# A change to a kernel

A Trainium2 kernel in raw Bass. Each change is traced through the code before it is run; then its result is given, and at the end why.

## The inputs

The reference program's inputs, by name, type and shape:

~~~text
x: float32 [64, 32, 256]
itok_B_0_7: int32 [64]
fside_8xS_0: float32 [8, 32]
itok_B_0_15: int32 [64]
L0_cond_weights: float32 [8, 32, 32]
L0_ffn_U: float32 [8, 256, 64]
L0_ffn_V: float32 [8, 64, 256]
L0_ffn_W1: float32 [256, 256]
L0_ffn_b1: float32 [256]
L0_ffn_W2: float32 [256, 8]
L0_ffn_b2: float32 [8]
L1_cond_W: float32 [16, 256, 256]
L1_cond_b: float32 [16, 256]
L1_ffn_gate_w: float32 [64, 256]
L1_ffn_w_gate: float32 [64, 176, 256]
L1_ffn_w_up: float32 [64, 176, 256]
L1_ffn_w_down: float32 [64, 256, 176]
L1_ffn_sh_gate: float32 [352, 256]
L1_ffn_sh_up: float32 [352, 256]
L1_ffn_sh_down: float32 [256, 352]
~~~

## The kernel

This version passes the check below. Parts that the changes do not touch are left out, as marked.

~~~python
from contextlib import ExitStack
import concourse.bass as bass
from concourse import mybir
F32 = mybir.dt.float32
BF16 = mybir.dt.bfloat16
I32 = mybir.dt.int32
U32 = mybir.dt.uint32
ALU = mybir.AluOpType
ACT = mybir.ActivationFunctionType
AX = mybir.AxisListType
P = 128
B, S, D = 64, 32, 256
N = B * S
NS0, NS1 = 8, 16
K0, R0 = 8, 64
E, TOPK, F, FS = 64, 6, 176, 352
CAP = 2 * ((N * TOPK + E - 1) // E)
DC = D // P
G = 4
GT = N // G
TG = GT // P
TT = N // P
BG = B // G
BT = P // S
KR = K0 * R0
KC = KR // P
TJ = CAP // P
LROWS = P * E * TJ
FR, FT = P, F - P
CU = 64
WROW = DC * (FR + CU + FT + FR) + D
SCH = [(0, P), (P, P), (2 * P, FS - 2 * P)]
NW = 8
UE = 4
assert TJ * P == CAP and G * GT == N and BG % NW == 0
def program(nc, x, xT, idq0, idb0, idb1, w0, fs0, W1, b1, W2, b2, VT, UT, cW, cb, gT, wblk, wdt, sgu, sd, out):
    ctx = ExitStack()
    with ctx:
        def sb(name, shape, dt=F32):
            return ctx.enter_context(nc.sbuf_tensor(name, shape, dt))
        def sem(name):
            return ctx.enter_context(nc.semaphore(name))
        rows = nc.dram_tensor("token_rows", [N + P, D], F32).ap()
        table = nc.dram_tensor("slot_table", [LROWS, 2], I32).ap()
        acc = [nc.dram_tensor(f"acc{j}", [N + P, D], F32).ap() for j in range(TJ)]
        ident = sb("ident", [P, P])
        identb = sb("identb", [P, P], BF16)
        tri = sb("tri", [P, P], BF16)
        onesb = sb("onesb", [P, P], BF16)
# ... lines 50 to 84 left out
        base = sb("base", [P, TT, D])
# ... lines 86 to 99 left out
        cw_s = sb("cw_s", [P, NW, DC, D])
# ... lines 101 to 110 left out
        OH = sb("OH", [P, TOPK, TG * E])
        M = sb("M", [P, TG * E], BF16)
        mc = sb("mc", [P, TG + 1, E], BF16)
# ... lines 114 to 117 left out
        sli = sb("sli", [P, TOPK, TG], I32)
        pair = sb("pair", [P, TG, TOPK, 2], I32)
        sil = sb("sil", [P, len(SCH), GT])
        hs = sb("hs", [P, len(SCH), GT])
        lst = sb("lst", [P, E * TJ, 2], I32)
        wb = sb("wb", [P, 2, WROW])
        wt = sb("wt", [FT, 2, D])
        ids = sb("ids", [P, UE, TJ], I32)
        wcol = sb("wcol", [P, UE, TJ])
        xg = sb("xg", [P, 2, TJ, D])
        xgT = sb("xgT", [P, 2, DC, CAP])
        sg = sb("sg", [P, 2, CAP])
        hh = sb("hh", [P, 2, 2, CAP])
        yo = sb("yo", [P, 2, TJ, D])
        yin = [t[:, 0:TJ * TG * D].rearrange("p (j t d) -> p j t d", j=TJ, d=D)
               for t in (cT_all[:, :, :].rearrange("p k n -> p (k n)"), cw_s[:, :, :, :].rearrange("p s k n -> p (s k n)"))]
        bank = [ctx.enter_context(nc.psum_tensor(f"bank{i}", [P, 512], F32)) for i in range(8)]
        bankb = bank[1][:, :].bitcast(BF16)
        def gcol(b, k, lo, n):
            o = k * (FR + CU + FT + FR) + lo
            return wb[:, b, o:o + n]
        def g_first(b, k): return gcol(b, k, 0, FR)
        def rest(b, k): return gcol(b, k, FR, CU + FT)
        def u_first(b, k): return gcol(b, k, FR + CU + FT, FR)
        def down_first(b): return wb[:, b, WROW - D:WROW]
        s_tick = sem("tick")
        s_const = sem("consts_made")
# ... lines 145 to 191 left out
        s_v = sem("vector_chain")
        s_sh = sem("shared_in_psum")
        s_sil = sem("shared_silu_ready")
        s_hs = sem("shared_hidden_ready")
        s_sdp = sem("shared_down_in_psum")
        s_sb = sem("shared_added")
        s_lst = sem("slot_table_loaded")
        s_wb = [sem(f"expert_weights_loaded{i}") for i in range(2)]
        s_ids2 = sem("slot_ids_copied")
        s_xg = [sem(f"tokens_gathered{i}") for i in range(2)]
        s_xp = sem("tokensT_in_psum")
        s_xs = sem("tokensT_ready_scalar")
        s_xv = sem("tokensT_ready_vector")
        s_gu = sem("gate_up_in_psum")
        s_sg = sem("silu_ready")
        s_hh = sem("expert_hidden_ready")
        s_dp = sem("down_in_psum")
        s_ys = sem("rows_ready_scalar")
        s_yv = sem("rows_ready_vector")
        s_acc = [sem(f"rows_added{j}") for j in range(TJ)]
# ... lines 212 to 215 left out
        ACC0 = 16
        PV = 28
        @block.sync
        def _(sp):
# ... lines 220 to 234 left out
            sp.dma_start(gTs[:, :, :], gT.rearrange("(k p) n -> p k n", p=P)).then_inc(s_w, 16)
            def cond_weights(n, slot):
                which = sp.value_load(i_b1[0:1, bass.ds(n, 1)], min_val=0, max_val=NS1 - 1)
                sp.dma_start(cw_s[:, slot, :, :], cW[bass.ds(which, 1), :, :].rearrange("a (k p) n -> p (a k) n", p=P))\
                  .then_inc(s_cw[slot], 16)
# ... lines 240 to 246 left out
            sp.dma_start(table.rearrange("(p n) c -> p (n c)", p=P), linit[:, :, :].rearrange("p n c -> p (n c)")).then_inc(s_init, 16)
            sp.dma_start(rows[N:N + P, :], zrow[:, :]).then_inc(s_init, 16)
            def group(g, last):
                if not last:
                    sp.wait_ge(s_mix, 2 * g + 2)
                    sp.sem_inc(s_tick, 1)
                    sp.dma_start(x_g[:, :, :], x[bass.ds((g + 1) * GT, GT), :].rearrange("(t p) d -> p t d", p=P)).then_inc(s_x, 16)
                    sp.wait_ge(s_x1, 2 * g + 2)
                    sp.sem_inc(s_tick, 1)
                    sp.dma_start(xT_g[:, :, :], xT[:, bass.ds((g + 1) * GT, GT)].rearrange("(k p) n -> p k n", p=P)).then_inc(s_xT, 16)
                for m in range(BG - NW if last else BG):
                    sp.wait_ge(s_cwf, g * BG + m + 1)
# ... lines 259 to 261 left out
                sp.sem_inc(s_tick, 1)
                sp.dma_start(rows[bass.ds(g * GT, GT), :].rearrange("(t p) d -> p t d", p=P), ctok[:, :, :]).then_inc(s_rows, 16)
            with sp.Fori(0, G - 1) as g:
                group(g, False)
            group(G - 1, True)
            def weights(e, b):
                sp.dma_start(wb[:, b, :], wblk[bass.ds(e, 1), :, :].rearrange("a p n -> p (a n)")).then_inc(s_wb[b], 16)
                sp.dma_start(wt[:, b, :], wdt[bass.ds(e, 1), :, :].rearrange("a p n -> p (a n)")).then_inc(s_wb[b], 16)
            weights(0, 0)
            weights(1, 1)
            sp.wait_ge(s_scat, 16 * TOPK * TT)
            sp.dma_start(lst[:, :, :].rearrange("p n c -> p (n c)"), table.rearrange("(p n) c -> p (n c)", p=P)).then_inc(s_lst, 16)
            with sp.Fori(0, E // 2 - 1) as i:
                for b in range(2):
                    sp.wait_ge(s_dp, TJ * (2 * i + b + 1))
                    sp.sem_inc(s_tick, 1)
                    weights(2 * i + b + 2, b)
            for q in range(G):
                for j in range(TJ):
                    if q == 0:
                        sp.wait_ge(s_acc[j], ACC0 + 16 * E)
                if q >= 2:
                    sp.wait_ge(s_fin, q - 1)
                for j in range(TJ):
                    sp.dma_start(yin[q % 2][:, j, :, :], acc[j][q * GT:(q + 1) * GT, :].rearrange("(t p) d -> p t d", p=P)).then_inc(s_yin[q % 2], 16)
                if q >= 1:
                    sp.wait_ge(s_fin, q)
                    sp.dma_start(out[(q - 1) * GT:q * GT, :].rearrange("(t p) d -> p t d", p=P), base[:, (q - 1) * TG:q * TG, :]).then_inc(s_out, 16)
            sp.wait_ge(s_fin, G)
            sp.dma_start(out[(G - 1) * GT:G * GT, :].rearrange("(t p) d -> p t d", p=P), base[:, (G - 1) * TG:G * TG, :]).then_inc(s_out, 16)
            sp.wait_ge(s_out, 16 * G)
        @block.gpsimd
        def _(pool):
            pool.sem_inc(s_pf, 1)
            pool.memset(zrow[:, :], 0.0)
            pool.memset(linit[:, :, :], 0)
            pool.memset(ident[:, :], 0.0)
            pool.memset(tri[:, :], 1.0)
            pool.memset(sel[:, :], 1.0)
            pool.memset(onesb[:, :], 1.0)
            pool.memset(ones8[:, :], 1.0)
            pool.iota(e_off_i[:, :], [[TJ, E]], base=0, channel_multiplier=0)
            pool.iota(iota_i[:, :], [[1, E]], base=0, channel_multiplier=0)
            pool.iota(pcol_i[:, :], [[0, 1]], base=0, channel_multiplier=1)
            pool.iota(tokid[:, :], [[P, TT]], base=0, channel_multiplier=1).then_inc(s_const, 1)
            pool.wait_ge(s_const, 1)
            pool.affine_select(out=ident[:, :], in_=ident[:, :], compare_op=ALU.not_equal, fill=1.0, base=0,
                               pattern=[[-1, P]], channel_multiplier=1)
            pool.affine_select(out=tri[:, :], in_=tri[:, :], compare_op=ALU.is_gt, fill=0.0, base=0,
                               pattern=[[1, P]], channel_multiplier=-1).then_inc(s_const, 1)
            selv = sel[:, :].rearrange("p (k r) -> p k r", r=R0)
            pool.affine_select(out=selv, in_=selv, compare_op=ALU.is_ge, fill=0.0, base=0,
                               pattern=[[-3, K0], [0, R0]], channel_multiplier=1)
            pool.iota(linit[:, :, 0], [[0, E * TJ]], base=N, channel_multiplier=1).then_inc(s_const, 1)
            pool.wait_ge(s_const, 3)
            pool.affine_select(out=selv, in_=selv, compare_op=ALU.is_ge, fill=0.0, base=2,
                               pattern=[[3, K0], [0, R0]], channel_multiplier=-1)
            pool.tensor_copy(identb[:, :], ident[:, :]).then_inc(s_const, 1)
            for j in range(TJ):
                pool.dma_start(acc[j].rearrange("(p r) d -> p r d", p=P),
                               zrow[:, :].unsqueeze(1).to_broadcast([P, (N + P) // P, D])).then_inc(s_acc[j], 16)
            pool.wait_ge(s_init, 32)
            with pool.Fori(0, G) as g:
                pool.wait_ge(s_pair, g + 1)
                pool.sem_inc(s_tick, 1)
                for t in range(TG):
                    for k in range(TOPK):
                        pool.indirect_dma_start(table, bass.IndirectOffsetOnAxis(sli[:, k, t:t + 1], 0),
                                                pair[:, t, k, :], None, bounds_check=LROWS - 1, oob_is_err=False)\
                            .then_inc(s_scat, 16)
                pool.wait_ge(s_scat, (g + 1) * 16 * TOPK * TG)
                pool.sem_inc(s_pf, 1)
            def gathers(e, u):
                b = u % 2
                pool.tensor_copy(ids[:, u % UE, :], lst[:, bass.ds(e * TJ, TJ), 0]).then_inc(s_ids2, 1)
                pool.tensor_copy(wcol[:, u % UE, :], lst[:, bass.ds(e * TJ, TJ), 1].bitcast(F32)).then_inc(s_ids2, 1)
                pool.wait_ge(s_ids2, 2 * e + 2)
                pool.sem_inc(s_tick, 1)
                for j in range(TJ):
                    pool.indirect_dma_start(xg[:, b, j, :], None, rows, bass.IndirectOffsetOnAxis(ids[:, u % UE, j:j + 1], 0))\
                        .then_inc(s_xg[b], 16)
            def scatters(e, u):
                for j in range(TJ):
                    if j == 0:
                        pool.wait_ge(s_ys, e + 2)
                        pool.sem_inc(s_tick, 1)
                    else:
                        pool.wait_ge(s_yv, 2 * e + j + 2)
                    pool.wait_ge(s_acc[j], ACC0 + 16 * e)
                    pool.sem_inc(s_tick, 1)
                    pool.indirect_dma_start(acc[j], bass.IndirectOffsetOnAxis(ids[:, u % UE, j:j + 1], 0),
                                            yo[:, u % 2, j, :], None, compute_op=ALU.add).then_inc(s_acc[j], 16)
            pool.wait_ge(s_lst, 16)
            pool.wait_ge(s_rows, 16 * G)
            gathers(0, 0)
            def experts(e0, last):
                for u in range(UE):
                    e = e0 + u
                    if not (last and u == UE - 1):
                        pool.wait_ge(s_xp, 2 * e + 2)
                        pool.sem_inc(s_tick, 1)
                        gathers(e + 1, u + 1)
                    scatters(e, u)
            with pool.Fori(0, E // UE - 1) as i:
                experts(i * UE, False)
            experts(E - UE, True)
        @block.scalar
        def _(act):
            act.sem_inc(s_ys, 1)
            act.wait_ge(s_cbp, 1)
            act.activation(cbT[:, :, :].rearrange("p k b -> p (k b)"), bank[7][:, 0:DC * B], ACT.Copy).then_inc(s_cbT, 1)
            with act.Fori(0, G) as g:
                act.wait_ge(s_mix, 2 * g + 1)
                act.activation(h0T[:, 0, :], bank[0][:, :], ACT.Copy).then_inc(s_h0, 1)
                for c in range(DC):
                    act.wait_ge(s_hp, 2 * g + 1 + c)
                    act.activation(hT[:, c, :], bank[2 + c][:, :], ACT.Relu, bias=b1s[:, c:c + 1]).then_inc(s_h, 1)
                act.wait_ge(s_e, g + 1)
                act.activation(alp[:, :, :], lg[:, :, :], ACT.Exp).then_inc(s_eo, 1)
                act.wait_ge(s_aTp, g + 1)
                act.activation(alT[:, :], bankb[0:3 * K0, 0:GT], ACT.Copy).then_inc(s_aT, 1)
                for c in range(KC):
                    act.wait_ge(s_sp, KC * g + c + 1)
                    if c >= 2:
                        act.wait_ge(s_z, KC * g + c - 1)
                    act.activation(spread[:, c % 2, :], bank[2 + c % 2][:, :], ACT.Copy).then_inc(s_spr, 1)
                for h in range(2):
                    act.wait_ge(s_x1p, 2 * g + h + 1)
                    act.activation(base[:, bass.ds(g * TG + 2 * h, 2), :],
                                   bank[4 + h][:, :].rearrange("p (t d) -> p t d", d=D), ACT.Copy).then_inc(s_base, 1)
                act.wait_ge(s_c, 2 * g + 2)
                act.activation(cT_all[:, :, bass.ds(g * GT, GT)], cT[:, :, :], ACT.Copy).then_inc(s_call, 1)
                for h in range(2):
                    act.wait_ge(s_ctp, 2 * g + h + 1)
                    act.activation(ctok[:, 2 * h:2 * h + 2, :].rearrange("p t d -> p (t d)"), bank[h][:, :], ACT.Copy).then_inc(s_ct, 1)
                act.wait_ge(s_m8, g + 1)
                act.activation(Lm[:, :, :], Lm[:, :, :], ACT.Exp).then_inc(s_m8e, 1)
                act.activation(v8m[:, :, :], v8m[:, :, :], ACT.Exp).then_inc(s_m8e, 1)
                act.wait_ge(s_rows, 16 * g + 16)
            with act.Fori(0, G) as g:
                for c, (lo, n) in enumerate(SCH):
                    act.wait_ge(s_sh, len(SCH) * g + c + 1)
                    act.activation(sil[0:n, c, :], bank[2 * c][0:n, :], ACT.Silu).then_inc(s_sil, 1)
            def tokens(e, u):
                act.wait_ge(s_xp, 2 * e + 1)
                act.activation(xgT[:, u % 2, 0, :], bank[0][:, 0:CAP], ACT.Copy).then_inc(s_xs, 1)
            def expert(e, u, last):
                act.wait_ge(s_gu, 3 * e + 1)
                act.activation(sg[:, 0, :], bank[2][:, 0:CAP], ACT.Silu).then_inc(s_sg, 1)
                act.wait_ge(s_gu, 3 * e + 3)
                act.activation(sg[0:FT, 1, :], bank[4][0:FT, 0:CAP], ACT.Silu).then_inc(s_sg, 1)
                if not last:
                    tokens(e + 1, u + 1)
                act.wait_ge(s_ids2, 2 * e + 2)
                act.wait_ge(s_acc[0], ACC0 - 16 + 16 * e)
                act.wait_ge(s_dp, TJ * e + 1)
                act.activation(yo[:, u % 2, 0, :], bank[5][:, 0:D], ACT.Copy, scale=wcol[:, u % UE, 0:1]).then_inc(s_ys, 1)
            tokens(0, 0)
            with act.Fori(0, E // UE - 1) as i:
                for u in range(UE):
                    expert(i * UE + u, u, False)
            for u in range(UE):
                expert(E - UE + u, u, u == UE - 1)
        @block.vector
        def _(dve):
            v = nc.vector
            done = [0, 0]
            def link(ins, g=0):
                done[1] += 1
                ins.then_inc(s_v, 1)
                dve.wait_ge(s_v, g * PV + (done[0] + done[1]))
            dve.sem_inc(s_yv, 2)
            v.memset(mc[:, :, :], 0.0)
            v.memset(gath0[:, :, :], 0.0)
            v.memset(bd[:, :, :], 0.0)
            dve.wait_ge(s_const, 1)
            v.tensor_copy(iota64[:, :], iota_i[:, :])
            v.tensor_copy(e_off[:, :], e_off_i[:, :])
# ... lines 440 to 443 left out
            link(v.tensor_copy(f_b1[:, :], i_b1[:, :]))
            v.tensor_scalar(oh1[:, :], f_b1[:, :], pcol[0:NS1, 0:1], None, ALU.is_equal).then_inc(s_dve0, 1)
            link(v.tensor_scalar(f_b0[:, :], f_b0[:, :], pcol[0:NS0, 0:1], None, ALU.is_equal))
            dve.wait_ge(s_wall, 16 * (BT + 1))
# ... lines 448 to 459 left out
            with dve.Fori(0, G) as g:
# ... lines 461 to 467 left out
                v.tensor_tensor(lg[:, :, :], lg[:, :, :], lgm[:, :].unsqueeze(2).to_broadcast([P, TG, K0]),
                                ALU.subtract).then_inc(s_e, 1)
                dve.wait_ge(s_eo, g + 1)
                link(v.reduce_sum(lgm[:, :], alp[:, :, :], AX.X), g)
# ... lines 472 to 478 left out
                for c in range(KC):
                    dve.wait_ge(s_vx, KC * g + c + 1)
                    dve.wait_ge(s_spr, KC * g + c + 1)
                    v.tensor_tensor(z[:, c, :], spread[:, c % 2, :], bank[4 + c][:, :], ALU.mult).then_inc(s_z, 1)
                dve.wait_ge(s_xT, 16 * g + 16)
                for c in range(DC):
                    dve.wait_ge(s_up, DC * g + c + 1)
                    v.tensor_tensor(x1T[:, c, :], xT_g[:, c, :], bank[c][:, :], ALU.add).then_inc(s_x1, 1)
                dve.wait_ge(s_cbT, 1)
                dve.wait_ge(s_cwf, BG * g + BG)
                for c in range(DC):
                    v.tensor_tensor(cT[:, c, :].rearrange("p (b s) -> p b s", s=S),
                                    bank[6 + c][:, :].rearrange("p (b s) -> p b s", s=S),
                                    cbT[:, c, bass.ds(g * BG, BG)].unsqueeze(2).to_broadcast([P, BG, S]), ALU.add).then_inc(s_c, 1)
                dve.wait_ge(s_rp, g + 1)
                link(v.tensor_copy(Ls[:, :, :].rearrange("p t e -> p (t e)"), bank[2][:, 0:TG * E]), g)
# ... lines 495 to 498 left out
                v.tensor_tensor(Lm[:, :, :], Ls[:, :, :], v8[:, :, 0:1].to_broadcast([P, TG, E]), ALU.subtract)
                v.tensor_tensor(v8m[:, :, :], v8[:, :, :], v8[:, :, 0:1].to_broadcast([P, TG, 8]), ALU.subtract).then_inc(s_m8, 1)
                for t in range(TG):
                    last = v.max_index(i8[:, t, :], v8[:, t, :], Ls[:, t, :])
# ... lines 503 to 531 left out
                v.scalar_tensor_tensor(sc[:, :].rearrange("p (t e) -> p t e", e=E), bank[3][:, 0:TG * E].rearrange("p (t e) -> p t e", e=E),
                                       float(E * TJ), e_off[:, :].unsqueeze(1).to_broadcast([P, TG, E]), ALU.mult, ALU.add).then_inc(s_rkr, 1)
                dve.wait_ge(s_rkr, g + 1)
                link(v.tensor_tensor(sa[:, :], sa[:, :], sbb[:, :], ALU.add), g)
                link(v.tensor_tensor(sc[:, :], sc[:, :], sa[:, :], ALU.add), g)
                link(v.tensor_tensor(OH[:, :, :], OH[:, :, :], sc[:, :].unsqueeze(1).to_broadcast([P, TOPK, TG * E]), ALU.mult), g)
                link(v.reduce_sum(slf[:, :, :], OH[:, :, :].rearrange("p k (t e) -> p k t e", e=E), AX.X), g)
                v.tensor_copy(sli[:, :, :], slf[:, :, :]).then_inc(s_pair, 1)
                assert done[1] == PV, done
            dve.wait_ge(s_base, 2 * G)
            with dve.Fori(0, G) as g:
                for c, (lo, n) in enumerate(SCH):
                    dve.wait_ge(s_sil, len(SCH) * g + c + 1)
                    v.tensor_tensor(hs[0:n, c, :], sil[0:n, c, :], bank[2 * c + 1][0:n, :], ALU.mult).then_inc(s_hs, 1)
                for h in range(2):
                    dve.wait_ge(s_sdp, 2 * g + h + 1)
                    rows2 = base[:, bass.ds(g * TG + 2 * h, 2), :]
                    v.tensor_tensor(rows2, rows2, bank[6 + h][:, :].rearrange("p (t d) -> p t d", d=D), ALU.add).then_inc(s_sb, 1)
            def tokens(e, u):
                dve.wait_ge(s_xp, 2 * e + 2)
                v.tensor_copy(xgT[:, u % 2, 1, :], bank[1][:, 0:CAP]).then_inc(s_xv, 1)
            def expert(e, u, last):
                dve.wait_ge(s_sg, 2 * e + 1)
                dve.wait_ge(s_gu, 3 * e + 2)
                v.tensor_tensor(hh[:, u % 2, 0, :], sg[:, 0, :], bank[3][:, 0:CAP], ALU.mult).then_inc(s_hh, 1)
                dve.wait_ge(s_sg, 2 * e + 2)
                v.tensor_tensor(hh[0:FT, u % 2, 1, :], sg[0:FT, 1, :], bank[4][CU:CU + FT, 0:CAP], ALU.mult).then_inc(s_hh, 1)
                if not last:
                    tokens(e + 1, u + 1)
                dve.wait_ge(s_ids2, 2 * e + 2)
                for j in range(1, TJ):
                    dve.wait_ge(s_acc[j], ACC0 - 16 + 16 * e)
                    dve.wait_ge(s_dp, TJ * e + j + 1)
                    v.tensor_scalar(yo[:, u % 2, j, :], bank[5 + j][:, 0:D], wcol[:, u % UE, j:j + 1], None, ALU.mult).then_inc(s_yv, 1)
            tokens(0, 0)
            with dve.Fori(0, E // UE - 1) as i:
                for u in range(UE):
                    expert(i * UE + u, u, False)
            for u in range(UE):
                expert(E - UE + u, u, u == UE - 1)
            for q in range(G):
                dve.wait_ge(s_yin[q % 2], 16 * TJ * (q // 2 + 1))
# ... lines 574 to 581 left out
        def _(pe):
# ... lines 583 to 590 left out
            with pe.Fori(0, G) as g:
# ... lines 592 to 601 left out
                for o in range(DC):
                    for c in range(DC):
                        last = mm(bank[2 + o][:, :], W1s[:, c, o * P:(o + 1) * P], h0T[:, c, :], start=c == 0, stop=c == DC - 1)
                    last.then_inc(s_hp, 1)
                def vx(o):
                    for c in range(DC):
                        last = mm(bank[4 + o][:, :], VTs[:, c, o * P:(o + 1) * P], h0T[:, c, :], start=c == 0, stop=c == DC - 1)
                    last.then_inc(s_vx, 1)
# ... lines 610 to 623 left out
                for c in range(KC):
                    if c >= 2:
                        pe.wait_ge(s_spr, KC * g + c - 1)
                    mm(bank[2 + c % 2][:, :], sel[:, c * P:(c + 1) * P], alT[:, :], start=True, stop=True).then_inc(s_sp, 1)
                pe.wait_ge(s_z, KC * g + KC)
                for o in range(DC):
# ... lines 630 to 656 left out
                for t in range(TG):
                    mm(bank[3][:, t * E:(t + 1) * E], tri[:, :], M[:, t * E:(t + 1) * E], start=True, stop=False)
                    last = mm(bank[3][:, t * E:(t + 1) * E], onesb[:, :], mc[:, t, :], start=False, stop=True)
                last.then_inc(s_rk, 1)
                pe.wait_ge(s_ct, 2 * g + 2)
                pe.wait_ge(s_rkr, g + 1)
            pe.wait_ge(s_ws, 16 * (1 + len(SCH)))
            pe.wait_ge(s_call, G)
            with pe.Fori(0, G) as g:
                for s_, (lo, n) in enumerate(SCH):
                    for a in range(2):
                        for c in range(DC):
                            last = mm(bank[2 * s_ + a][0:n, :], sgus[:, c, a, lo:lo + n], cT_all[:, c, bass.ds(g * GT, GT)],
                                      start=c == 0, stop=c == DC - 1)
                    last.then_inc(s_sh, 1)
                pe.wait_ge(s_hs, len(SCH) * (g + 1))
                for t in range(TG):
                    for s_, (lo, n) in enumerate(SCH):
                        last = mm(bank[6 + t // 2][:, (t % 2) * D:(t % 2 + 1) * D], hs[0:n, s_, t * P:(t + 1) * P], sds[0:n, s_, :],
                                  start=s_ == 0, stop=s_ == len(SCH) - 1)
                    if t % 2:
                        last.then_inc(s_sdp, 1)
                pe.wait_ge(s_sb, 2 * g + 2)
            def run(e0, i2, last):
                for u in range(UE):
                    e = e0 + u
                    pe_expert(e, u, i2 + (u // 2 + 1), i2 + ((u + 1) // 2 + 1), last and u == UE - 1)
            def pe_expert(e, u, mine, nexts, last_one):
                b = u % 2
                pe.wait_ge(s_wb[b], 32 * mine)
                pe.wait_ge(s_xs, e + 1)
                pe.wait_ge(s_xv, e + 1)
                for o, w, n in ((2, g_first, FR), (3, u_first, FR), (4, rest, CU + FT)):
                    for c in range(DC):
                        last = mm(bank[o][0:n, 0:CAP], w(b, c), xgT[:, b, c, :], start=c == 0, stop=c == DC - 1)
                    last.then_inc(s_gu, 1)
                if not last_one:
                    pe_tokens(u + 1, nexts)
                pe.wait_ge(s_hh, 2 * e + 2)
                pe.wait_ge(s_ys, e + 1)
                pe.wait_ge(s_yv, 2 * e + 2)
                for j in range(TJ):
                    o = bank[5 + j][:, 0:D]
                    mm(o, hh[:, b, 0, j * P:(j + 1) * P], down_first(b), start=True, stop=False)
                    mm(o, hh[0:FT, b, 1, j * P:(j + 1) * P], wt[:, b, :], start=False, stop=True).then_inc(s_dp, 1)
            def pe_tokens(u, mine):
                b = u % 2
                pe.wait_ge(s_xg[b], 16 * TJ * mine)
                for c in range(DC):
                    for j in range(TJ):
                        last = tr(bank[c][:, j * P:(j + 1) * P], xg[:, b, j, c * P:(c + 1) * P], ident[:, :])
                    last.then_inc(s_xp, 1)
            pe_tokens(0, 1)
            with pe.Fori(0, E // UE - 1) as i:
                run(i * UE, i * (UE // 2), False)
            run(E - UE, (E - UE) // 2, True)
IN = ["x", "xT", "idq0", "idb0", "idb1", "w0", "fs0", "W1", "b1", "W2", "b2", "VT", "UT", "cW", "cb", "gT", "wblk", "wdt", "sgu", "sd"]
def kernel(x, itok_B_0_7, fside_8xS_0, itok_B_0_15, L0_cond_weights, L0_ffn_U, L0_ffn_V, L0_ffn_W1, L0_ffn_b1,
           L0_ffn_W2, L0_ffn_b2, L1_cond_W, L1_cond_b, L1_ffn_gate_w, L1_ffn_w_gate, L1_ffn_w_up, L1_ffn_w_down,
           L1_ffn_sh_gate, L1_ffn_sh_up, L1_ffn_sh_down):
    import numpy as np
    import concourse.bacc as bacc
    from concourse.bass_utils import run_bass_kernel_spmd
    x2 = np.asarray(x).reshape(N, D)
    ids0, ids1 = np.asarray(itok_B_0_7), np.asarray(itok_B_0_15)
    def packed(w_gate, w_up, w_down):
        g = np.asarray(w_gate).transpose(0, 2, 1).reshape(E, DC, P, F).transpose(0, 2, 1, 3)
        u = np.asarray(w_up).transpose(0, 2, 1).reshape(E, DC, P, F).transpose(0, 2, 1, 3)
        gap = np.zeros((E, P, DC, CU - FT), g.dtype)
        gu = np.concatenate([g, gap, u[..., FR:], u[..., :FR]], axis=3).reshape(E, P, WROW - D)
        d = np.asarray(w_down).transpose(0, 2, 1)
        return np.concatenate([gu, d[:, :FR]], axis=2), d[:, FR:]
    wblk, wdt = packed(L1_ffn_w_gate, L1_ffn_w_up, L1_ffn_w_down)
    arrays = {
        "x": x2, "xT": x2.T,
        "idq0": np.repeat(ids0.reshape(TT, BT).T, S, axis=0),
        "idb0": np.repeat(ids0.reshape(1, B), NS0, axis=0),
        "idb1": np.repeat(ids1.reshape(1, B), NS1, axis=0),
        "w0": L0_cond_weights, "fs0": fside_8xS_0,
        "W1": L0_ffn_W1, "b1": np.asarray(L0_ffn_b1).reshape(DC, P).T, "W2": L0_ffn_W2, "b2": L0_ffn_b2,
        "VT": np.asarray(L0_ffn_V).reshape(KR, D).T,
        "UT": np.asarray(L0_ffn_U).transpose(0, 2, 1).reshape(KR, D),
        "cW": L1_cond_W, "cb": L1_cond_b, "gT": np.asarray(L1_ffn_gate_w).T,
        "wblk": wblk, "wdt": wdt,
        "sgu": np.stack([np.asarray(L1_ffn_sh_gate).T, np.asarray(L1_ffn_sh_up).T], axis=1),
        "sd": np.asarray(L1_ffn_sh_down).T,
    }
    nc = bacc.Bacc("TRN2", target_bir_lowering=False, num_devices=1)
    aps = []
    for name in IN:
        a = np.ascontiguousarray(arrays[name])
        arrays[name] = a
        aps.append(nc.dram_tensor(f"in_{name}", a.shape, mybir.dt.from_np(a.dtype), kind="ExternalInput").ap())
    out = nc.dram_tensor("out_y", (N, D), F32, kind="ExternalOutput").ap()
    program(nc, *aps, out)
    r = run_bass_kernel_spmd(nc, [{f"in_{k}": a for k, a in arrays.items()}], core_ids=[0])
    return r.results[0]["out_y"].reshape(B, S, D)
~~~

## The check

Each version is built for the chip and then run in the instruction-level simulator with its race detector on. The run must end, and the outputs must be finite and agree with the reference within bounds. A version can fail by a data race, a semaphore race, a deadlock, NaN or inf, wrong values, a read of memory that it has not written, or a refusal by the build. The simulator fills memory that was never written with NaN and refuses most reads of bytes that still belong to an earlier tile. The race detector takes semaphore waits and drains, with what follows from them, as order. Queue order serves between TensorE's matmuls and transposes, except in the row-tile case below; on another engine it does not order a compute instruction's write after an earlier compute instruction's read, whatever the distance. It also counts as data races, when nothing orders them, two engines on one PSUM bank and 32-partition quadrant, reads included; two matmuls from different row tiles of one tiling mode into one bank and quadrant; and two Pool instructions in which different Q7 cores both read or both write the same 16 partitions, the cores being counted from each operand's start partition. A wait on an engine's compute instruction covers its earlier compute instructions. Most reads of SBUF or PSUM bytes last written under another tensor's name are refused, padding included.

## Change 1, to the kernel above

~~~diff
--- before.py
+++ after.py
@@ -122,9 +122,17 @@
         lst = sb("lst", [P, E * TJ, 2], I32)
         wb = sb("wb", [P, 2, WROW])
         wt = sb("wt", [FT, 2, D])
+        flags = sb("flags", [P, 3, E], I32)
+        third = sb("third", [P, E])
+        last_wait = sb("last_wait", [P, 1], I32)
+        seen = sb("seen", [P, E])
+        fl = sb("fl", [P, E])
+        xw_i = sb("xw_i", [P, E], I32)
+        ones16 = sb("ones16", [P, E])
         ids = sb("ids", [P, UE, TJ], I32)
         wcol = sb("wcol", [P, UE, TJ])
-        xg = sb("xg", [P, 2, TJ, D])
+        xg = cw_s[:, :, :, :].rearrange("p s k n -> p (s k n)")[:, 0:UE * TJ * D]\
+            .rearrange("p (u j d) -> p u j d", j=TJ, d=D)
         xgT = sb("xgT", [P, 2, DC, CAP])
         sg = sb("sg", [P, 2, CAP])
         hh = sb("hh", [P, 2, 2, CAP])
@@ -195,10 +203,14 @@
         s_hs = sem("shared_hidden_ready")
         s_sdp = sem("shared_down_in_psum")
         s_sb = sem("shared_added")
+        s_cnt = sem("choice_counts_in_psum")
+        s_flags = sem("flags_ready")
+        s_land = sem("rows_landed")
+        s_fl = sem("flags_chain")
         s_lst = sem("slot_table_loaded")
         s_wb = [sem(f"expert_weights_loaded{i}") for i in range(2)]
         s_ids2 = sem("slot_ids_copied")
-        s_xg = [sem(f"tokens_gathered{i}") for i in range(2)]
+        s_xg = [sem(f"tokens_gathered{i}") for i in range(UE)]
         s_xp = sem("tokensT_in_psum")
         s_xs = sem("tokensT_ready_scalar")
         s_xv = sem("tokensT_ready_vector")
@@ -273,13 +285,14 @@
             sp.dma_start(lst[:, :, :].rearrange("p n c -> p (n c)"), table.rearrange("(p n) c -> p (n c)", p=P)).then_inc(s_lst, 16)
             with sp.Fori(0, E // 2 - 1) as i:
                 for b in range(2):
-                    sp.wait_ge(s_dp, TJ * (2 * i + b + 1))
+                    sp.wait_ge(s_dp, 2 * (2 * i + b + 1))
                     sp.sem_inc(s_tick, 1)
                     weights(2 * i + b + 2, b)
             for q in range(G):
-                for j in range(TJ):
-                    if q == 0:
+                if q == 0:
+                    for j in range(2):
                         sp.wait_ge(s_acc[j], ACC0 + 16 * E)
+                    sp.wait_ge(s_land, E + 2)
                 if q >= 2:
                     sp.wait_ge(s_fin, q - 1)
                 for j in range(TJ):
@@ -293,6 +306,7 @@
         @block.gpsimd
         def _(pool):
             pool.sem_inc(s_pf, 1)
+            pool.sem_inc(s_land, 1)
             pool.memset(zrow[:, :], 0.0)
             pool.memset(linit[:, :, :], 0)
             pool.memset(ident[:, :], 0.0)
@@ -302,6 +316,8 @@
             pool.memset(ones8[:, :], 1.0)
             pool.iota(e_off_i[:, :], [[TJ, E]], base=0, channel_multiplier=0)
             pool.iota(iota_i[:, :], [[1, E]], base=0, channel_multiplier=0)
+            pool.iota(xw_i[:, :], [[2 * 16, E // UE], [0, UE]], base=2 * 16, channel_multiplier=0)
+            pool.memset(ones16[:, :], 1.0)
             pool.iota(pcol_i[:, :], [[0, 1]], base=0, channel_multiplier=1)
             pool.iota(tokid[:, :], [[P, TT]], base=0, channel_multiplier=1).then_inc(s_const, 1)
             pool.wait_ge(s_const, 1)
@@ -331,40 +347,59 @@
                             .then_inc(s_scat, 16)
                 pool.wait_ge(s_scat, (g + 1) * 16 * TOPK * TG)
                 pool.sem_inc(s_pf, 1)
+            def flag(field, e):
+                return pool.value_load(flags[0:1, field, bass.ds(e, 1)], min_val=0, max_val=16 * (E + 1) + 32 * E)
             def gathers(e, u):
-                b = u % 2
                 pool.tensor_copy(ids[:, u % UE, :], lst[:, bass.ds(e * TJ, TJ), 0]).then_inc(s_ids2, 1)
                 pool.tensor_copy(wcol[:, u % UE, :], lst[:, bass.ds(e * TJ, TJ), 1].bitcast(F32)).then_inc(s_ids2, 1)
+                used = flag(0, e)
                 pool.wait_ge(s_ids2, 2 * e + 2)
                 pool.sem_inc(s_tick, 1)
-                for j in range(TJ):
-                    pool.indirect_dma_start(xg[:, b, j, :], None, rows, bass.IndirectOffsetOnAxis(ids[:, u % UE, j:j + 1], 0))\
-                        .then_inc(s_xg[b], 16)
+                def gather(j):
+                    pool.indirect_dma_start(xg[:, u % UE, j, :], None, rows,
+                                            bass.IndirectOffsetOnAxis(ids[:, u % UE, j:j + 1], 0)).then_inc(s_xg[u % UE], 16)
+                gather(0)
+                gather(1)
+                with pool.If(used > 0):
+                    gather(2)
             def scatters(e, u):
-                for j in range(TJ):
-                    if j == 0:
-                        pool.wait_ge(s_ys, e + 2)
-                        pool.sem_inc(s_tick, 1)
-                    else:
-                        pool.wait_ge(s_yv, 2 * e + j + 2)
-                    pool.wait_ge(s_acc[j], ACC0 + 16 * e)
-                    pool.sem_inc(s_tick, 1)
+                used = flag(0, e)
+                landed2 = flag(1, e)
+                def scatter(j):
                     pool.indirect_dma_start(acc[j], bass.IndirectOffsetOnAxis(ids[:, u % UE, j:j + 1], 0),
                                             yo[:, u % 2, j, :], None, compute_op=ALU.add).then_inc(s_acc[j], 16)
+                for j in range(2):
+                    pool.wait_ge(s_acc[j], ACC0 + 16 * e)
+                pool.wait_ge(s_acc[2], landed2)
+                pool.sem_inc(s_land, 1)
+                pool.wait_ge(s_ys, e + 2)
+                pool.sem_inc(s_tick, 1)
+                scatter(0)
+                pool.wait_ge(s_yv, e + 2)
+                pool.sem_inc(s_tick, 1)
+                scatter(1)
+                with pool.If(used > 0):
+                    scatter(2)
+            pool.wait_ge(s_flags, 1)
             pool.wait_ge(s_lst, 16)
             pool.wait_ge(s_rows, 16 * G)
             gathers(0, 0)
+            gathers(1, 1)
             def experts(e0, last):
                 for u in range(UE):
                     e = e0 + u
-                    if not (last and u == UE - 1):
+                    if not (last and u >= UE - 2):
                         pool.wait_ge(s_xp, 2 * e + 2)
                         pool.sem_inc(s_tick, 1)
-                        gathers(e + 1, u + 1)
+                        gathers(e + 2, u + 2)
                     scatters(e, u)
             with pool.Fori(0, E // UE - 1) as i:
                 experts(i * UE, False)
             experts(E - UE, True)
+            for j in range(2):
+                pool.wait_ge(s_acc[j], ACC0 + 16 * E)
+            pool.wait_ge(s_acc[2], pool.value_load(last_wait[0:1, 0:1], min_val=1, max_val=16 * (E + 1)))
+            pool.sem_inc(s_land, 1)
         @block.scalar
         def _(act):
             act.sem_inc(s_ys, 1)
@@ -402,20 +437,30 @@
                 for c, (lo, n) in enumerate(SCH):
                     act.wait_ge(s_sh, len(SCH) * g + c + 1)
                     act.activation(sil[0:n, c, :], bank[2 * c][0:n, :], ACT.Silu).then_inc(s_sil, 1)
+            def by_size(used, work):
+                with act.If(used > 0):
+                    work(CAP)
+                with act.Else():
+                    work(2 * P)
+            def flag(e):
+                return act.value_load(flags[0:1, 0, bass.ds(e, 1)], min_val=0, max_val=1)
             def tokens(e, u):
                 act.wait_ge(s_xp, 2 * e + 1)
-                act.activation(xgT[:, u % 2, 0, :], bank[0][:, 0:CAP], ACT.Copy).then_inc(s_xs, 1)
+                by_size(flag(e), lambda n: act.activation(xgT[:, u % 2, 0, 0:n], bank[0][:, 0:n], ACT.Copy).then_inc(s_xs, 1))
             def expert(e, u, last):
+                def silus(n):
+                    act.activation(sg[:, 0, 0:n], bank[2][:, 0:n], ACT.Silu).then_inc(s_sg, 1)
+                    act.wait_ge(s_gu, 3 * e + 3)
+                    act.activation(sg[0:FT, 1, 0:n], bank[4][0:FT, 0:n], ACT.Silu).then_inc(s_sg, 1)
                 act.wait_ge(s_gu, 3 * e + 1)
-                act.activation(sg[:, 0, :], bank[2][:, 0:CAP], ACT.Silu).then_inc(s_sg, 1)
-                act.wait_ge(s_gu, 3 * e + 3)
-                act.activation(sg[0:FT, 1, :], bank[4][0:FT, 0:CAP], ACT.Silu).then_inc(s_sg, 1)
+                by_size(flag(e), silus)
                 if not last:
                     tokens(e + 1, u + 1)
                 act.wait_ge(s_ids2, 2 * e + 2)
-                act.wait_ge(s_acc[0], ACC0 - 16 + 16 * e)
-                act.wait_ge(s_dp, TJ * e + 1)
+                act.wait_ge(s_land, e + 1)
+                act.wait_ge(s_dp, 2 * e + 1)
                 act.activation(yo[:, u % 2, 0, :], bank[5][:, 0:D], ACT.Copy, scale=wcol[:, u % UE, 0:1]).then_inc(s_ys, 1)
+            act.wait_ge(s_flags, 1)
             tokens(0, 0)
             with act.Fori(0, E // UE - 1) as i:
                 for u in range(UE):
@@ -430,7 +475,7 @@
                 done[1] += 1
                 ins.then_inc(s_v, 1)
                 dve.wait_ge(s_v, g * PV + (done[0] + done[1]))
-            dve.sem_inc(s_yv, 2)
+            dve.sem_inc(s_yv, 1)
             v.memset(mc[:, :, :], 0.0)
             v.memset(gath0[:, :, :], 0.0)
             v.memset(bd[:, :, :], 0.0)
@@ -538,6 +583,27 @@
                 link(v.reduce_sum(slf[:, :, :], OH[:, :, :].rearrange("p k (t e) -> p k t e", e=E), AX.X), g)
                 v.tensor_copy(sli[:, :, :], slf[:, :, :]).then_inc(s_pair, 1)
                 assert done[1] == PV, done
+            steps = [0]
+            def flink(ins):
+                steps[0] += 1
+                ins.then_inc(s_fl, 1)
+                dve.wait_ge(s_fl, steps[0])
+            dve.wait_ge(s_cnt, 1)
+            flink(v.tensor_scalar(third[:, :], bank[3][:, 0:E], float(2 * P) + 0.5, None, ALU.is_ge))
+            flink(v.tensor_tensor_scan(seen[:, :], ones16[:, :], third[:, :], 0.0, ALU.mult, ALU.add))
+            v.tensor_copy(flags[:, 0, :], third[:, :])
+            flink(v.tensor_tensor(fl[:, :], seen[:, :], third[:, :], ALU.subtract))
+            flink(v.tensor_scalar(flags[:, 1, :], fl[:, :], 16.0, float(ACC0), ALU.mult, ALU.add))
+            flink(v.tensor_scalar(fl[:, :], seen[:, :], 16.0, float(ACC0), ALU.mult, ALU.add))
+            v.tensor_copy(last_wait[:, :], fl[:, E - 1:E])
+            for u in range(UE):
+                last = v.tensor_tensor_scan(seen[:, u:E:UE], ones16[:, 0:E:UE], third[:, u:E:UE], 0.0, ALU.mult, ALU.add)
+            flink(last)
+            v.tensor_copy(fl[:, :], xw_i[:, :]).then_inc(s_fl, 1)
+            steps[0] += 1
+            dve.wait_ge(s_fl, steps[0])
+            flink(v.scalar_tensor_tensor(fl[:, :], seen[:, :], 16.0, fl[:, :], ALU.mult, ALU.add))
+            v.tensor_copy(flags[:, 2, :], fl[:, :]).then_inc(s_flags, 1)
             dve.wait_ge(s_base, 2 * G)
             with dve.Fori(0, G) as g:
                 for c, (lo, n) in enumerate(SCH):
@@ -547,22 +613,37 @@
                     dve.wait_ge(s_sdp, 2 * g + h + 1)
                     rows2 = base[:, bass.ds(g * TG + 2 * h, 2), :]
                     v.tensor_tensor(rows2, rows2, bank[6 + h][:, :].rearrange("p (t d) -> p t d", d=D), ALU.add).then_inc(s_sb, 1)
+            def by_size(used, work):
+                with dve.If(used > 0):
+                    work(CAP)
+                with dve.Else():
+                    work(2 * P)
+            def flag(e):
+                return dve.value_load(flags[0:1, 0, bass.ds(e, 1)], min_val=0, max_val=1)
             def tokens(e, u):
                 dve.wait_ge(s_xp, 2 * e + 2)
-                v.tensor_copy(xgT[:, u % 2, 1, :], bank[1][:, 0:CAP]).then_inc(s_xv, 1)
+                by_size(flag(e), lambda n: v.tensor_copy(xgT[:, u % 2, 1, 0:n], bank[1][:, 0:n]).then_inc(s_xv, 1))
             def expert(e, u, last):
+                def hidden(n):
+                    v.tensor_tensor(hh[:, u % 2, 0, 0:n], sg[:, 0, 0:n], bank[3][:, 0:n], ALU.mult).then_inc(s_hh, 1)
+                    dve.wait_ge(s_sg, 2 * e + 2)
+                    v.tensor_tensor(hh[0:FT, u % 2, 1, 0:n], sg[0:FT, 1, 0:n], bank[4][CU:CU + FT, 0:n], ALU.mult).then_inc(s_hh, 1)
+                used = flag(e)
                 dve.wait_ge(s_sg, 2 * e + 1)
                 dve.wait_ge(s_gu, 3 * e + 2)
-                v.tensor_tensor(hh[:, u % 2, 0, :], sg[:, 0, :], bank[3][:, 0:CAP], ALU.mult).then_inc(s_hh, 1)
-                dve.wait_ge(s_sg, 2 * e + 2)
-                v.tensor_tensor(hh[0:FT, u % 2, 1, :], sg[0:FT, 1, :], bank[4][CU:CU + FT, 0:CAP], ALU.mult).then_inc(s_hh, 1)
+                by_size(used, hidden)
                 if not last:
                     tokens(e + 1, u + 1)
+                used = flag(e)
                 dve.wait_ge(s_ids2, 2 * e + 2)
-                for j in range(1, TJ):
-                    dve.wait_ge(s_acc[j], ACC0 - 16 + 16 * e)
-                    dve.wait_ge(s_dp, TJ * e + j + 1)
-                    v.tensor_scalar(yo[:, u % 2, j, :], bank[5 + j][:, 0:D], wcol[:, u % UE, j:j + 1], None, ALU.mult).then_inc(s_yv, 1)
+                dve.wait_ge(s_land, e + 1)
+                dve.wait_ge(s_dp, 2 * e + 1)
+                def rows_out(j):
+                    return v.tensor_scalar(yo[:, u % 2, j, :], bank[5 + j][:, 0:D], wcol[:, u % UE, j:j + 1], None, ALU.mult)
+                with dve.If(used > 0):
+                    rows_out(2)
+                dve.wait_ge(s_dp, 2 * e + 2)
+                rows_out(1).then_inc(s_yv, 1)
             tokens(0, 0)
             with dve.Fori(0, E // UE - 1) as i:
                 for u in range(UE):
@@ -660,6 +741,7 @@
                 last.then_inc(s_rk, 1)
                 pe.wait_ge(s_ct, 2 * g + 2)
                 pe.wait_ge(s_rkr, g + 1)
+            mm(bank[3][:, 0:E], onesb[:, :], mc[:, TG, :], start=True, stop=True).then_inc(s_cnt, 1)
             pe.wait_ge(s_ws, 16 * (1 + len(SCH)))
             pe.wait_ge(s_call, G)
             with pe.Fori(0, G) as g:
@@ -677,39 +759,56 @@
                     if t % 2:
                         last.then_inc(s_sdp, 1)
                 pe.wait_ge(s_sb, 2 * g + 2)
-            def run(e0, i2, last):
-                for u in range(UE):
-                    e = e0 + u
-                    pe_expert(e, u, i2 + (u // 2 + 1), i2 + ((u + 1) // 2 + 1), last and u == UE - 1)
-            def pe_expert(e, u, mine, nexts, last_one):
+            def flag(field, e):
+                return pe.value_load(flags[0:1, field, bass.ds(e, 1)], min_val=0, max_val=16 * (E + 1) + 32 * E)
+            def by_size(used, work):
+                with pe.If(used > 0):
+                    work(TJ)
+                with pe.Else():
+                    work(2)
+            def tokens(e, u):
+                def work(tiles):
+                    for c in range(DC):
+                        for j in range(tiles):
+                            last = tr(bank[c][:, j * P:(j + 1) * P], xg[:, u % UE, j, c * P:(c + 1) * P], ident[:, :])
+                        last.then_inc(s_xp, 1)
+                used = flag(0, e)
+                pe.wait_ge(s_xg[u % UE], flag(2, e))
+                by_size(used, work)
+            def expert(e, n2, u, last):
                 b = u % 2
-                pe.wait_ge(s_wb[b], 32 * mine)
+                def gate_up(tiles):
+                    n = tiles * P
+                    for o, w, m in ((2, g_first, FR), (3, u_first, FR), (4, rest, CU + FT)):
+                        for c in range(DC):
+                            ins = mm(bank[o][0:m, 0:n], w(b, c), xgT[:, b, c, 0:n], start=c == 0, stop=c == DC - 1)
+                        ins.then_inc(s_gu, 1)
+                def down(j):
+                    o = bank[5 + j][:, 0:D]
+                    mm(o, hh[:, b, 0, j * P:(j + 1) * P], down_first(b), start=True, stop=False)
+                    return mm(o, hh[0:FT, b, 1, j * P:(j + 1) * P], wt[:, b, :], start=False, stop=True)
+                used = flag(0, e)
+                pe.wait_ge(s_wb[b], 32 * n2)
                 pe.wait_ge(s_xs, e + 1)
                 pe.wait_ge(s_xv, e + 1)
-                for o, w, n in ((2, g_first, FR), (3, u_first, FR), (4, rest, CU + FT)):
-                    for c in range(DC):
-                        last = mm(bank[o][0:n, 0:CAP], w(b, c), xgT[:, b, c, :], start=c == 0, stop=c == DC - 1)
-                    last.then_inc(s_gu, 1)
-                if not last_one:
-                    pe_tokens(u + 1, nexts)
+                by_size(used, gate_up)
+                if not last:
+                    tokens(e + 1, u + 1)
+                used = flag(0, e)
                 pe.wait_ge(s_hh, 2 * e + 2)
                 pe.wait_ge(s_ys, e + 1)
-                pe.wait_ge(s_yv, 2 * e + 2)
-                for j in range(TJ):
-                    o = bank[5 + j][:, 0:D]
-                    mm(o, hh[:, b, 0, j * P:(j + 1) * P], down_first(b), start=True, stop=False)
-                    mm(o, hh[0:FT, b, 1, j * P:(j + 1) * P], wt[:, b, :], start=False, stop=True).then_inc(s_dp, 1)
-            def pe_tokens(u, mine):
-                b = u % 2
-                pe.wait_ge(s_xg[b], 16 * TJ * mine)
-                for c in range(DC):
-                    for j in range(TJ):
-                        last = tr(bank[c][:, j * P:(j + 1) * P], xg[:, b, j, c * P:(c + 1) * P], ident[:, :])
-                    last.then_inc(s_xp, 1)
-            pe_tokens(0, 1)
+                pe.wait_ge(s_yv, e + 1)
+                with pe.If(used > 0):
+                    down(2)
+                down(0).then_inc(s_dp, 1)
+                down(1).then_inc(s_dp, 1)
+            pe.wait_ge(s_flags, 1)
+            tokens(0, 0)
             with pe.Fori(0, E // UE - 1) as i:
-                run(i * UE, i * (UE // 2), False)
-            run(E - UE, (E - UE) // 2, True)
+                for u in range(UE):
+                    expert(i * UE + u, i * (UE // 2) + u // 2 + 1, u, False)
+            for u in range(UE):
+                expert(E - UE + u, (E - UE) // 2 + u // 2 + 1, u, u == UE - 1)
 IN = ["x", "xT", "idq0", "idb0", "idb1", "w0", "fs0", "W1", "b1", "W2", "b2", "VT", "UT", "cW", "cb", "gT", "wblk", "wdt", "sgu", "sd"]
 def kernel(x, itok_B_0_7, fside_8xS_0, itok_B_0_15, L0_cond_weights, L0_ffn_U, L0_ffn_V, L0_ffn_W1, L0_ffn_b1,
            L0_ffn_W2, L0_ffn_b2, L1_cond_W, L1_cond_b, L1_ffn_gate_w, L1_ffn_w_gate, L1_ffn_w_up, L1_ffn_w_down,
~~~

### Trace

1. The hunks, in order.
- SBUF: new `flags`, `third`, `last_wait`, `seen`, `fl`, `xw_i`, `ones16`; `xg` becomes a four-slot view of `cw_s`.
- Semaphores: new `s_cnt`, `s_flags`, `s_land`, `s_fl`; `s_xg` grows from 2 to 4.
- Sync: the weight reload waits on `2 * (...)` of `s_dp`; the final reads wait on `s_acc[0..1]` and `s_land`.
- Pool: new iota and memset; the third gather and scatter become conditional; gathers run two experts ahead; `s_land` is incremented.
- Scalar: work is sized by flag; `s_land` replaces `s_acc[0]`.
- Vector: the flag computation, which reads `bank[3]`; sized work; `s_yv` now gets one increment per expert.
- TensorE: a count matmul into `bank[3]`; sized transposes, gate/up and down.

2. Sizes. CAP = 2*192 = 384, TJ = 3, DC = 2, TG = 4. `cw_s` holds 8*2*256 = 4096 floats per partition, and the view takes 4*3*256 = 3072, so it fits. SBUF shrinks: 6144 bytes of `xg` go, and the new tensors take 768 + 4 + 5*256 = 2052 bytes. The view carries the name of `cw_s`, so the name rule holds.

3. Can a gather overwrite conditional weights still being read? The first gather follows `pool.wait_ge(s_rows, 16 * G)`. Those row stores carry `ctok`, which comes from `s_ctp` matmuls. The wait in front of the store is in the part of group that is left out. On the printed lines, `s_call` and `ctok` follow `s_c`, which follows the conditional matmuls. No fault shows here.

4. Constants. `xw_i` is 32 + 32*(e//4). Field 2 adds 16 times the strided running count of large experts in the same slot. For e = 0: 32, or 48 with a third tile. For e = 5 with no large expert: 64 on `s_xg[1]`, after gathers 1 and 5. For e = 63: 512 plus the thirds. This matches two or three DMAs of 16 each. Slot reuse: gather e+4 is issued in iteration e+2 after `s_xp` reaches 2(e+2)+2, so TensorE has passed its wait for e. No foreign increment meets it.

5. Where are the new constants written? Pool writes `xw_i` and `ones16` before the `tokid` iota that increments `s_const`, and Vector has `dve.wait_ge(s_const, 1)`. A wait on an engine's compute instruction covers its earlier compute instructions, so both are ordered.

6. The flag chain on Vector. `third` is linked, and the `seen` scan is linked. The copy to field 0 is covered by the next `flink`. `last_wait` reads `fl`, and `fl` is rewritten only after `flink(last)`, which covers that read. The scans write disjoint columns u, u+4, and so on. Field 1 is 16 + 16 times the earlier large experts. Same-engine order is complete inside the chain. Threshold 256.5 on a count means a rank of 256 or more exists, because `tri` keeps i > p and ranks start at 0. The scans take two SBUF inputs starting at partition 0, so both share a quadrant.

7. The count matmul: `mm(bank[3][:, 0:E], onesb[:, :], mc[:, TG, :], start=True, stop=True).then_inc(s_cnt, 1)`. Before it, `pe.wait_ge(s_rkr, g + 1)` ends the last group, so the earlier Vector read of the rank bank is over. The writer of `mc[:, TG, :]` is left out; if it precedes the `s_rkr` instruction, it is covered. The Vector read `v.tensor_scalar(third[:, :], bank[3][:, 0:E], ...)` waits `s_cnt` 1, so write before read is ordered.

8. Who uses bank 3 next, and does it wait for that read? TensorE goes on with `pe.wait_ge(s_ws, 16 * (1 + len(SCH)))`, then `pe.wait_ge(s_call, G)`, then the shared loop. With g = 0, s_ = 0 the targets are `bank[2 * s_ + a]`: a = 0 is bank 2 and a = 1 is bank 3, partitions 0 to 127, columns 0 to 511. The first two matmuls go to bank 2, the next two to bank 3.
- `s_call` is incremented by Scalar's `cT_all` copies, which wait on `s_c` inside the group loop. None follows the `third` instruction.
- `s_ws` counts shared-weight loads. Its DMAs are not among the changed lines, and no changed line makes them wait on `s_fl` or `s_flags`.
- The `third` instruction increments only `s_fl`, and only Vector waits on `s_fl`. `s_flags` is waited on by TensorE only at `pe.wait_ge(s_flags, 1)`, after the whole shared loop.

9. Could an indirect chain order it? The first TensorE wait that Vector work could satisfy is `pe.wait_ge(s_hs, len(SCH) * (g + 1))`. Vector's `hs` products follow the flag chain in program order, but that wait comes after all three chunks of matmuls, so after the bank 3 write. The read of `bank[3]` and the write by the g = 0, a = 1 matmul are therefore unordered. They share all four quadrants of one bank, columns 0 to 63 included. The Trainium skill's PSUM page says two engines on one bank and quadrant at once raise a collision, and that a colliding reader mostly gets wrong data. The original had no Vector read after `s_rkr`, so the gap is new.

10. The remaining places. `s_land`: it starts at 1, and `scatters(e)` raises it to e+2 after all earlier adds have landed. Scalar and Vector wait e+1 for expert e, meaning adds through e-2 have landed, which frees `yo[:, u % 2]`. The last value is E+2 = 66, matching Sync. `ids` slot (e+2)%4 was used by scatter e-2, which landed before `scatters(e-1)` proceeded.

11. `s_yv`: it starts at 1; expert e brings it to e+2, and TensorE waits e+1. `down(2)` precedes `down(0)`, so Vector's `s_dp` 2e+1 covers bank 7. `rows_out(2)` precedes `rows_out(1)`, whose increment covers it. Vector reads `flags` in `tokens` after `s_xp`, which follows TensorE's `s_flags` wait. The unread third columns of `xgT` and `hh` are never touched when the flag is 0. For expert 0, Pool gathers 0 and 1 before needing `s_xp` 2, so no cycle appears.

12. Weighing. The expert loop's counts close. The riskiest access that stays open is Vector's read of `bank[3]` against the shared matmul into bank 3, with no wait on the reader. It exists on every schedule and comes before the expert loop starts. Wrong flags from an overwritten count would only follow from it. The forecast is that the race detector reports a PSUM race between these two engines.

Verdict before the run: it fails with a data race (chance of passing: 4 in 100).

### Result

The version failed with a data race.

~~~text
PsumBankConflict: PSUM bank conflict (core 0): DVE READ(bank3) and the earlier PE WRITE(bank3) both use PSUM bank 3, partitions 0-31, and nothing orders them: the earlier instruction is PE instruction #603 and engine DVE is only synchronized with PE instructions through #595.
Prior Instruction I-3348 :  PE Matmult out=[dt.float32@bank3_set:[[512, 128], [1, 512]]] in=[dt.float32@cT_all_set:R[PE_tmp_3340][[4096, 128], [1, 512]], dt.float32@sgus_set+1184:[[1408, 128], [1, 128]]] start_tensor_calc=False stop_tensor_calc=True tile_size=(128, 128) tile_position=(0, 0)  update:S[shared_in_psum]++1
Current Instruction I-2420 : DVE TensorScalarPtr wait:S[choice_counts_in_psum]>=1 out=[dt.float32@third_set:[[64, 128], [1, 64]]] in=[dt.float32@bank3_set:[[512, 128], [1, 64]], 256.5] op0=AluOpType.is_ge reverse0=False op1=AluOpType.bypass reverse1=False apply_transpose=False is_tensor_scalar_addr=False is_scalar_tensor_tensor=False is_tensor_tensor_scan=False negate_second_output=False  update:S[flags_chain]++1
~~~

## Trying a fix

Steps 8 and 9 already found this: the message's DVE TensorScalarPtr I-2420 is the `third` instruction, and PE Matmult I-3348, PE instruction #603, is the shared matmul into bank 3. DVE's knowledge of PE ends at #595 through `s_cnt`. TensorE lacks a wait for that read.

~~~diff
--- before.py
+++ after.py
@@ -743,4 +743,5 @@
                 pe.wait_ge(s_rkr, g + 1)
             mm(bank[3][:, 0:E], onesb[:, :], mc[:, TG, :], start=True, stop=True).then_inc(s_cnt, 1)
+            pe.wait_ge(s_fl, 1)
             pe.wait_ge(s_ws, 16 * (1 + len(SCH)))
             pe.wait_ge(s_call, G)
~~~

The first increment of `s_fl` comes from the instruction that reads the counts, so the shared matmuls now start after that read. Vector waits for 1 itself before it issues the later increments, so no foreign increment can meet the new wait. The read needs only `s_cnt`, which TensorE raises before it waits, so no cycle arises. The main remaining risk is a fault hidden behind this one, in the views of `cw_s` or in the conditional blocks. Chance of passing: 85 in 100.

The patched version passed the check.

The pass confirms that the wait orders the two accesses; the patched version was not run on a chip. The patch cures the fault: `s_fl` reaches 1 only when the read of `bank[3]` is done. It gives up the overlap of that read with the shared matmuls into banks 0, 1 and 2, which did not need it. No part of the change is lost, and the printed lines show no other place to mend.

## Why change 1 failed

The deciding rule is in the check: two engines on one PSUM bank and quadrant need an order between them, reads included. In the passing kernel the bank's last group-loop read precedes `pe.wait_ge(s_rkr, g + 1)`; the later reads are covered by `s_hs` and `s_hh`. The Trainium skill's PSUM page makes the rule real on silicon: a colliding reader mostly gets wrong data.

The trace in hindsight. Steps 8 and 9 decided it. Step 8 is false in "With g = 0, s_ = 0 the targets": those are banks 0 and 1; banks 2 and 3 belong to s_ = 1. Its "The first two matmuls go to bank 2, the next two to bank 3" is false too: matmuls five and six write bank 2, seven and eight bank 3. Step 9's "The original had no Vector read after `s_rkr`" is false: the shared loop reads `bank[2 * c + 1]`, bank 3 at c = 1, and the expert loop reads `bank[3]`; both are guarded. Steps 3 and 7 rested partly on left-out lines. The message settles that nothing unseen orders the pair. The patched version leaves the lines of steps 10 and 11 as they were, and the simulator raised no objection to them.

To carry over. When a PSUM bank gains a new reader after a loop, evaluate the bank index of the following matmul loop for each trip, and, before TensorE first rewrites the quadrants that were read, find a wait of TensorE's that follows from that reader or from a later compute instruction of its engine, directly or through waits of other engines.
